# Rotary latent attention gated by a routed expert layer, with residual

A Trainium2 kernel in raw Bass, and a series of changes to it. Each change is traced through the code, then its result is given.

Each engine runs its own program: a `start`, 64 slots (eight batches of eight head pairs), and an `experts` phase inserted before slot 40. In the slots the tensor engine computes scores, transposed probabilities, values and outputs in PSUM banks, while the vector, scalar and Pool engines do row maxima, exponentials, scaling and rotary sums. Normalised token rows are turned in five groups (`TURNS`), split into high and low parts, and projected to latents and router logits. Tokens are scattered to `sorted_x` by expert, the expert layer runs tile by tile, and its result is gathered back as a gate that multiplies the attention output before `x` is added. Counting semaphores order everything across engines, and many buffers alternate between two halves.

## The inputs

The reference program's inputs, by name, type and shape:

~~~text
L0_attn_x: float32 [8, 256, 128]
L0_attn_wq: float32 [1024, 128]
L0_attn_w_kv_down: float32 [64, 128]
L0_attn_w_k_up: float32 [1024, 64]
L0_attn_w_v_up: float32 [1024, 64]
L0_attn_wo: float32 [128, 1024]
L0_ffn_gate_w: float32 [128, 8]
L0_ffn_gate_b: float32 [8]
L0_ffn_w1: float32 [8, 128, 512]
L0_ffn_b1: float32 [8, 512]
L0_ffn_w2: float32 [8, 512, 128]
L0_ffn_b2: float32 [8, 128]
~~~

## The kernel

This version passes the check below. Parts that the changes do not touch are left out, as marked.

~~~python
from contextlib import ExitStack
import numpy as np
import concourse.bass as bass
from concourse import mybir
F32 = mybir.dt.float32
F32R = mybir.dt.float32r
BF16 = mybir.dt.bfloat16
I32 = mybir.dt.int32
U32 = mybir.dt.uint32
ALU = mybir.AluOpType
ACT = mybir.ActivationFunctionType
X_AXIS = mybir.AxisListType.X
P = 128
B, S, C = 8, 256, 128
NT = B * S // P
H, HD = 16, 64
HALF = HD // 2
LAT = 64
NG = 4
HPG = H // NG
NP = H // 2
NI = 2 * NG
E, FF = 8, 512
FB = FF // P
TOP_K = 2
NR = NT + E - 2
FW = FF + FB
LN_EPS = 1e-5
NEG = -1e30
SW = P + S
NQ = 4
TQ = NT // NQ
QW = TQ * P
DW = LAT + E
LEAD = 5
G_LEAD = LEAD * NP
TURNS = ((0, 2), (2, 4), (4, 8), (8, 12), (12, 16))
W_PARTS = NG
TWO_J = 20
COUNT_SLOT = 18
SCATTER_SLOT = 22
GATHER_SLOT = G_LEAD + 3
GATHER_ORDER = (10, 11, 0, 1, 2, 3, 12, 13, 4, 5, 6, 7, 8, 9, 14, 15)
FINALS = {48: 0, 50: 5, 52: 1, 54: 2, 56: 3, 58: 6, 60: 4}
FINAL_ORDER = tuple(FINALS.values()) + (7,)
Z_PART = 18
def host_constants():
    f = np.float32
    inv = (f(1.0) / f(10000.0) ** (np.arange(0, HD, 2, dtype=f) / f(HD))).astype(f)
    ang = np.arange(S, dtype=f)[None, :] * np.tile(inv, HPG)[:, None]
# ... lines 51 to 53 left out
    return {
        "c_rot": np.stack([np.concatenate([cos, -sin], 1), np.concatenate([sin, cos], 1)], 1).astype(f),
        "c_ident": np.eye(P, dtype=f),
        "c_mask": np.where(k[None, :] > k[:, None], f(NEG), f(0.0)).astype(f),
        "c_before": (k[:, None] < k[None, :]).astype(f),
        "c_expert": np.broadcast_to(e, (P, NT, E)).astype(f),
        "c_excl": np.broadcast_to((e[None, :] < e[:, None]).astype(f), (P, E, E)).copy(),
        "c_incl": np.broadcast_to((e[None, :] <= e[:, None]).astype(f), (P, E, E)).copy(),
        "c_tile": np.broadcast_to(np.arange(NR, dtype=f)[:, None], (P, NR, E)).copy(),
    }
def wait(eng, s, v):
    if not isinstance(v, int) or v > 0:
        eng.wait_ge(s, v)
def build(nc, x, wqT, w_dgT, w_kupT, w_vup, woT, gate_b, w1, b1, w2, b2,
          c_rot, c_ident, c_mask, c_before, c_expert, c_excl, c_incl, c_tile, out):
    with ExitStack() as ctx:
        def sb(name, shape, dt=F32):
            return ctx.enter_context(nc.sbuf_tensor(name, shape, dt))
        def sem(name):
            return ctx.enter_context(nc.semaphore(name))
        bank = [ctx.enter_context(nc.psum_tensor(f"bank{i}", [P, 512], F32)) for i in range(8)]
        s_bank, t_bank, j_bank, w_bank, o_bank, y_bank = bank[0:2], bank[2:4], bank[4], bank[5], bank[6], bank[7]
        sorted_x = nc.dram_tensor("sorted_x", [NR * P, C], F32).ap()
        sorted_g = nc.dram_tensor("sorted_g", [NR * P, C], F32).ap()
# ... lines 78 to 109 left out
        ctxT = sb("ctxT", [P, NP, S])
        y_keep = sb("y_keep", [P, LEAD, 2 * C])
        gated = sb("gated", [P, 2 * C])
        res = sb("res", [P, 2, 2 * C])
        wdg = sb("wdg", [C, DW])
        wdg_h = sb("wdg_h", [C, DW], F32R)
# ... lines 116 to 155 left out
        NC_IN = 5
# ... lines 157 to 195 left out
        pos_ready = sem("pos_ready")
        tile_ready = sem("tile_ready")
        cnt_read = sem("cnt_read")
        scattered = sem("scattered")
        proj_done = sem("proj_done")
        rope_done = sem("rope_done")
        staged_ready = sem("staged_ready")
        qk_in = [sem(f"qk_in{i}") for i in range(NG)]
        scores_done = sem("scores_done")
        masked_ready = sem("masked_ready")
        exp_done = sem("exp_done")
        rden_ready = sem("rden_ready")
        probs_ready = [[sem(f"probs_ready{i}{k}") for k in range(2)] for i in range(2)]
        probsT_done = sem("probsT_done")
        probsT_ready = sem("probsT_ready")
        pv_done = sem("pv_done")
        ctx_ready = sem("ctx_ready")
        y_step = sem("y_step")
        y_read = sem("y_read")
        res_ready = sem("res_ready")
        out_done = [sem(f"out_done{i}") for i in range(2)]
        xs_in = sem("xs_in")
        xsT_done = sem("xsT_done")
        xsT_ready = sem("xsT_ready")
        h_done = sem("h_done")
        hid_ready = sem("hid_ready")
        w1_ready = sem("w1_ready")
        e_done = sem("e_done")
        z_ready = sem("z_ready")
        g_ready = sem("g_ready")
        g_out = sem("g_out")
        g_in = [sem(f"g_in{b}") for b in range(B)]
        rows = (slice(0, P), slice(P, SW))
        w_part = [slice(i * S, (i + 1) * S) for i in range(W_PARTS)]
        def program(start, slot, finish, experts):
            start()
            for g in range(B * NP):
                if g == G_LEAD:
                    finish(LEAD - 1)
                    experts()
                slot(g)
            finish(B - 1)
        def scaler(g, i, k):
            busy = SCATTER_SLOT <= g - 1 < SCATTER_SLOT + NT or GATHER_SLOT <= g - 1 < GATHER_SLOT + NT
            if g >= B * NP - 3:
                return ("vector", "pool")[i]
            return "pool" if k or not busy else ("vector", "scalar")[i]
        def take_turns(eng, g, i, k):
            if g and scaler(g - 1, i, k) != scaler(g, i, k):
                eng.wait_ge(probs_ready[i][k], g)
        def turned_to(u):
            t0, t1 = TURNS[u]
            return (bank[0], o_bank, w_bank, w_bank, w_bank)[u][:, 0:(t1 - t0) * P]
        def latents_to(u):
            t0, t1 = TURNS[u]
            return (bank[1], bank[0], w_bank, w_bank, w_bank)[u][0:DW, 0:(t1 - t0) * P]
        def tokens(u):
            return slice(TURNS[u][0] * P, TURNS[u][1] * P)
        def logits_at(u):
            return slice(0, QW) if u > 1 else tokens(u)
        def over_tiles(eng, step):
            step(-1, 1)
            step(0, 0)
            step(1, 1)
            with eng.Fori(1, NR // 2 - 1) as m:
                step(2 * m, 0)
                step(2 * m + 1, 1)
            step(NR - 2, 0)
            step(NR - 1, 1)
        def experts_of(engine, first, count):
            return nc.values_load_multi_w_load_instructions(
                tile_e[0:1, bass.ds(first, count)], engines=[engine], min_val=0, max_val=E - 1)[1]
        def has(t, lead):
            return not isinstance(t, int) or 0 <= t + lead < NR
        def bank_of(m):
            return bank[4 + m % 2] if m < NI or m - NI >= TWO_J else j_bank
        half_rows = [slice(HD * i, HD * i + HD) for i in range(2)]
        block = ctx.enter_context(nc.Block())
        def place_halves(eng, n, halves):
            for half in halves:
                for pair in range(2):
                    eng.dma_start(qk_sb[half::2, :, 2 * (n % NG) + pair, :],
                                  staged[HD * pair:HD * pair + HD, n % 2, half]).then_inc(qk_in[n % NG], 16)
        @block.sync
        def _(sp):
            def place(n, halves=(0, 1)):
                sp.wait_ge(staged_ready, 2 * n + 2)
                wait(sp, scores_done, 2 * n + 2 - NP)
                place_halves(sp, n, halves)
            def start():
                xv = x.rearrange("b (n p) c -> p (b n) c", p=P)
                def rows_in(u):
                    n = slice(*TURNS[u])
                    sp.dma_start(x_sb[:, n, :], xv[:, n, :]).then_inc(x_in[u], 16)
# ... lines 290 to 315 left out
                    sp.dma_start(w1_view[:, :, 0:FF], w1.rearrange("e c f -> c e f")).then_inc(f_in, 16)
                    sp.dma_start(w1_view[:, :, FF:FW], b1).then_inc(f_in, 16)
                elif k == 1:
                    for i in range(FB):
                        sp.dma_start(w2_sb[:, i], w2.rearrange("e (k p) c -> k p e c", p=P)[i]).then_inc(f_in, 16)
                else:
                    sp.dma_start(b2_all[:], b2.rearrange("e c -> (e c)").rearrange("(a n) -> a n", a=1)
                                 .broadcast_to([P, E * C])).then_inc(fb_in, 16)
                    sp.wait_ge(zero_ready, 1)
                    sp.dma_start(sorted_x.rearrange("(j p) c -> p j c", p=P),
                                 zeros.unsqueeze(1).broadcast_to([P, NR, C])).then_inc(zero_out, 16)
            def store(k):
                b = FINAL_ORDER[k]
                sp.wait_ge(res_ready, k + 1)
                sp.dma_start(out[b].rearrange("(n p) c -> p n c", p=P),
                             res[:, k % 2].rearrange("p (n c) -> p n c", c=C)).then_inc(out_done[k % 2], 16)
            def load(first, last):
                sp.dma_start(z[:, first:last, :],
                             sorted_x.rearrange("(j p) c -> p j c", p=P)[:, first:last, :]).then_inc(xs_in, 16)
            def slot(g):
                if g in FINALS:
                    store(FINAL_ORDER.index(FINALS[g]))
                if g == G_LEAD - 1:
                    sp.wait_ge(scattered, 16 * NT)
                    load(0, 4)
                    sp.wait_ge(xs_in, 16)
                    load(4, NR)
                if g % 2 and g + NI < B * NP:
                    place((g + NI) // 2)
                if g in (1, 3, 5):
                    expert_weights(g // 2)
            def finish(b):
                if b == B - 1:
                    store(B - 1)
            def experts():
                for q, n in enumerate((slice(0, Z_PART), slice(Z_PART, NR))):
                    sp.wait_ge(g_ready, q + 1)
                    sp.dma_start(sorted_g.rearrange("(j p) c -> p j c", p=P)[:, n, :], z[:, n, :]).then_inc(g_out, 16)
            program(start, slot, finish, experts)
            for i in range(2):
                sp.wait_ge(out_done[i], 16 * B // 2)
        @block.gpsimd
        def _(pool):
            def rotated(m):
                n = m // 2
                pool.wait_ge(rope_done, m + 1)
                if n >= 2:
                    pool.wait_ge(qk_in[(n - 2) % NG], 64 * ((n - 2) // NG + 1))
                pool.tensor_tensor(staged[:, n % 2, :, m % 2, :], rot_out[:, m % 2, :, 0:S], rot_out[:, m % 2, :, S:2 * S],
                                   op=ALU.add).then_inc(staged_ready, 1)
            def scale(g):
                for i in range(2):
                    for k, c in enumerate(rows):
                        if scaler(g, i, k) == "pool":
                            take_turns(pool, g, i, k)
                            pool.wait_ge(rden_ready, g + 1)
                            wait(pool, probsT_done, 2 * g - 3 + i)
                            pool.tensor_scalar(probs[:, g % 2, i, c], pexp[:, g % 2, i, c], rden[:, g % 2, i, k:k + 1],
                                               1.0, ALU.mult, ALU.mult).then_inc(probs_ready[i][k], 1)
            def scatter(n):
                if n == 0:
                    pool.wait_ge(zero_out, 16)
                    pool.wait_ge(pos_ready, 1)
                pool.indirect_dma_start(
                    out=sorted_x, out_offset=bass.IndirectOffsetOnAxis(ap=pos[:, n:n + 1], axis=0),
                    in_=xn[:, n, :], in_offset=None).then_inc(scattered, 16)
            def gather(n):
                pool.wait_ge(scattered, 16 * NT)
                pool.wait_ge(g_out, 32)
                pool.indirect_dma_start(
                    out=gate[:, n, :], out_offset=None, in_=sorted_g,
                    in_offset=bass.IndirectOffsetOnAxis(ap=pos[:, n:n + 1], axis=0)).then_inc(g_in[n // 2], 16)
            def rstd(u):
                n = slice(*TURNS[u])
                pool.wait_ge(var_ready, u + 1)
                pool.tensor_tensor(rstd_all[:, n], veps[:, n], halfneg[:, n], op=ALU.pow).then_inc(rstd_ready, 1)
            def key_low(i):
                c = w_part[i]
                pool.wait_ge(wk_high, i + 1)
                pool.tensor_tensor(wk_l[:, c], wkup[:, c], wk_h[:, c].bitcast(F32), op=ALU.subtract).then_inc(wk_low, 1)
            def start():
# ... lines 397 to 400 left out
                rstd(0)
                key_low(0)
                rstd(1)
                key_low(1)
                key_low(2)
                rotated(0)
                rotated(1)
                key_low(3)
                for m in range(2, 7):
                    rotated(m)
                scale(0)
                rotated(7)
            def slot(g):
                if g + 1 < B * NP and g != G_LEAD:
                    scale(g + 1)
                if g + NI < B * NP:
                    rotated(g + NI)
                if SCATTER_SLOT <= g < SCATTER_SLOT + NT:
                    scatter(g - SCATTER_SLOT)
                if GATHER_SLOT <= g < GATHER_SLOT + NT:
                    gather(GATHER_ORDER[g - GATHER_SLOT])
                if g in (1, 5, 9):
                    rstd(2 + g // 4)
            def experts():
                ids = [None] * 2
                def own_weights(t, i):
                    wait(pool, h_done, t - 1)
                    wait(pool, hid_ready, t - 1)
                    pool.tensor_copy(w1_own[:, i, :], w1_sb[:, bass.ds(ids[i] * FW, FW)]).then_inc(w1_ready, 1)
                def step(t, i):
                    if has(t, 2):
                        if i == 0:
                            ids[:] = experts_of(mybir.EngineType.Pool, t + 2, 2)
                        own_weights(t + 2, i)
                pool.wait_ge(tile_ready, 1)
                pool.wait_ge(f_in, 16 * (2 + FB))
                ids[:] = experts_of(mybir.EngineType.Pool, 0, 2)
                own_weights(0, 0)
                own_weights(1, 1)
                scale(G_LEAD + 1)
                step(0, 0)
                step(1, 1)
                with pool.Fori(1, NR // 2 - 1) as m:
                    step(2 * m, 0)
                    step(2 * m + 1, 1)
            program(start, slot, lambda b: None, experts)
        @block.vector
        def _(dve):
            step = [0]
            def then(ins):
                step[0] += 1
                ins.then_inc(dve_step, 1)
                dve.wait_ge(dve_step, step[0])
            def rotate(m):
                dve.wait_ge(proj_done, m + 1)
                wait(dve, staged_ready, m - 1)
                dve.tensor_tensor(rot_out[:, m % 2], bank_of(m)[:].unsqueeze(1).broadcast_to([P, 2, 2 * S]), rot[:],
                                  op=ALU.mult).then_inc(rope_done, 1)
            def row_max(g):
                dve.wait_ge(scores_done, g + 1)
                wait(dve, exp_done, 2 * g - 2)
                for i in range(2):
                    for k, c in enumerate(rows):
                        t = dve.tensor_tensor_reduce(masked[:, g % 2, i, c], s_bank[i][:, c], mask[:, c], -1.0, -NEG * 1e8,
                                                     ALU.add, ALU.min, negmax[:, g % 2, i, k:k + 1])
                    t.then_inc(masked_ready, 1)
            def denominators(g):
                dve.wait_ge(exp_done, 2 * g + 2)
                dve.reciprocal(rden[:, g % 2].rearrange("p i k -> p (i k)"),
                               rowsum[:, g % 2].rearrange("p i k -> p (i k)")).then_inc(rden_ready, 1)
            def scale(g):
                for i in range(2):
                    for k, c in enumerate(rows):
                        if scaler(g, i, k) == "vector":
                            take_turns(dve, g, i, k)
                            dve.wait_ge(rden_ready, g + 1)
                            wait(dve, probsT_done, 2 * g - 3 + i)
                            dve.tensor_scalar(probs[:, g % 2, i, c], pexp[:, g % 2, i, c], rden[:, g % 2, i, k:k + 1],
                                              None, ALU.mult).then_inc(probs_ready[i][k], 1)
            def stats(u, first=0, last=TQ):
                tiles = range(*TURNS[u])[first:last]
                dve.wait_ge(x_in[u], 16)
                for n in tiles:
                    m = dve.bn_stats(st6[:, n, :], x_sb[:, n, :])
                then(m)
                for n in tiles:
                    m = dve.bn_aggr(mv[:, n, :], st6[:, n, :])
                then(m)
            def variances(u):
                n = slice(*TURNS[u])
                dve.tensor_scalar(veps[:, n], mv[:, n, 1], LN_EPS, None, ALU.add).then_inc(var_ready, 1)
            def normalise(u):
                dve.wait_ge(rstd_ready, u + 1)
                for n in range(*TURNS[u]):
                    dve.tensor_scalar(xn[:, n, :], x_sb[:, n, :], mv[:, n, 0:1], rstd_all[:, n:n + 1],
                                      ALU.subtract, ALU.mult).then_inc(xn_ready, 1)
            def turned_low(u):
                dve.wait_ge(xT_high, u + 1)
                c = tokens(u)
                dve.tensor_tensor(xnT_l[:, c], turned_to(u), xnT_h[:, c].bitcast(F32), op=ALU.subtract).then_inc(xT_low, 1)
            def latents_low(u):
                dve.wait_ge(latT_high, u + 1)
                c = tokens(u)
                dve.tensor_tensor(latT[LAT:P, c], latents_to(u)[0:LAT, :], latT[0:LAT, c].bitcast(F32),
                                  op=ALU.subtract).then_inc(latT_low, 1)
            def logits(q):
                n = slice(q * TQ, (q + 1) * TQ)
                src = y_bank if q == 0 else w_bank
                dve.wait_ge(lat_copied, q + 1)
                if q == 0:
                    dve.wait_ge(gb_in, 16)
                dve.tensor_tensor(lg[:, n, :], src[:, TQ * LAT:TQ * DW].rearrange("p (n e) -> p n e", e=E),
                                  gb[:].unsqueeze(1).broadcast_to([P, TQ, E]), op=ALU.add).then_inc(lg_ready, 1)
            def best(q):
                dve.wait_ge(lg_ready, q + 1)
                for k in range(q * TQ, (q + 1) * TQ):
                    last = dve.max(top[:, k, :], lg[:, k, :])
                then(last)
            def best_at(q):
                for k in range(q * TQ, (q + 1) * TQ):
                    last = dve.max_index(topi[:, k, :], top[:, k, :], lg[:, k, :])
                then(last)
            def route_hot():
                then(dve.tensor_copy(topf[:], topi[:, :, 0:2]))
                then(dve.tensor_reduce(estar[:], topf[:], X_AXIS, ALU.max))
                dve.wait_ge(c_in, 16 * NC_IN)
                then(dve.tensor_tensor(hot[:], cex[:], estar[:].unsqueeze(2).broadcast_to([P, NT, E]), op=ALU.is_equal))
                dve.tensor_copy(hot16[:], hot[:]).then_inc(hot_ready, 1)
            def count_tiles():
                dve.wait_ge(cnt_read, 1)
                then(dve.tensor_scalar(cnt_i[:], counts[:, NT * E:], float(P - 1), None, ALU.add))
                then(dve.tensor_scalar(tiles_i[:], cnt_i[:], 7, None, ALU.arith_shift_right))
                then(dve.tensor_copy(tiles_f[:], tiles_i[:]))
            def first_tiles():
# ... lines 535 to 541 left out
            def places():
                then(dve.tensor_tensor(rank[:], rank[:], hot[:], op=ALU.mult))
                then(dve.tensor_reduce(place_f[:], rank[:], X_AXIS, ALU.add))
                dve.tensor_copy(pos[:], place_f[:]).then_inc(pos_ready, 1)
            def tile_experts():
                then(dve.tensor_tensor(cmp[:], cum[0:1, 1, :].unsqueeze(1).broadcast_to([1, NR, E]), ctile[:], op=ALU.is_le))
                then(dve.tensor_reduce(tef[:], cmp[:], X_AXIS, ALU.add))
                dve.tensor_scalar(tile_e[:], tef[:], float(E - 1), None, ALU.min).then_inc(tile_ready, 1)
            def weight_low(s_high, v, lo, hi, whole, k, s_low):
                dve.wait_ge(s_high, v)
                dve.scalar_tensor_tensor(out=lo, in0=whole, scalar=k, in1=hi.bitcast(F32), op0=ALU.mult,
                                         op1=ALU.subtract).then_inc(s_low, 1)
            def query_low(i):
                c = w_part[i]
                weight_low(wq_high, i + 1, wq_l[:, c], wq_h[:, c], wq_in[:, c], HD ** -0.5, wq_low)
            def start():
# ... lines 558 to 568 left out
                dve.wait_ge(rot_in, 16)
                rotate(0)
                query_low(1)
                turned_low(1)
                rotate(1)
                query_low(2)
                rotate(2)
                latents_low(1)
                rotate(3)
                query_low(3)
                rotate(4)
                rotate(5)
                dve.wait_ge(m_in, 32)
                dve.wait_ge(zero_ready, 2)
                row_max(0)
                rotate(6)
                row_max(1)
                denominators(0)
                rotate(7)
                logits(0)
            def take_y(b):
                dve.wait_ge(y_step, NP * b + NP)
                dve.tensor_copy(y_keep[:, b, :], y_bank[:, 0:2 * C]).then_inc(y_read, 1)
            def finalise(b):
                k = FINAL_ORDER.index(b)
                dve.wait_ge(g_in[b], 32)
                g2 = gate[:, 2 * b:2 * b + 2, :].rearrange("p n c -> p (n c)")
                if b >= LEAD:
                    dve.wait_ge(y_step, NP * b + NP)
                    m = dve.tensor_tensor(gated[:], y_bank[:, 0:2 * C], g2, op=ALU.mult)
                    m.then_inc(y_read, 1)
                    dve.wait_ge(y_read, b + 1)
                else:
                    then(dve.tensor_tensor(gated[:], y_keep[:, b, :], g2, op=ALU.mult))
                wait(dve, out_done[k % 2], 16 * (k // 2))
                dve.tensor_tensor(res[:, k % 2], gated[:], x_sb[:, 2 * b:2 * b + 2, :].rearrange("p n c -> p (n c)"),
                                  op=ALU.add).then_inc(res_ready, 1)
            def slot(g):
                if g % NP == 2 and 0 < g // NP < LEAD:
                    take_y(g // NP - 1)
                if g in FINALS and FINALS[g] >= LEAD:
                    finalise(FINALS[g])
                if g in (4, 8, 12):
                    turned_low(g // 4 + 1)
                if g in (5, 9, 13):
                    latents_low(g // 4 + 1)
                if g in (7, 11, 15):
                    logits(g // 4)
                if g + 2 < B * NP:
                    row_max(g + 2)
                if g + 1 < B * NP and g != G_LEAD:
                    denominators(g + 1)
                    scale(g + 1)
                if g == 0:
                    stats(2, 0, 2)
                if g == 1:
                    stats(2, 2, 4)
                    variances(2)
                if g == 2:
                    normalise(2)
                if g == 3:
                    best(0)
                    best_at(0)
                if g == 4:
                    stats(3, 0, 2)
                if g == 5:
                    stats(3, 2, 4)
                    variances(3)
                if g == 6:
# ... lines 638 to 652 left out
                if g == 14:
                    dve.wait_ge(c_in, 16 * NC_IN)
                    dve.tensor_copy(cbef16[:], cbef).then_inc(hot_ready, 1)
                if g == COUNT_SLOT - 1:
                    route_hot()
                if g == COUNT_SLOT + 1:
                    count_tiles()
                if g == COUNT_SLOT + 2:
                    first_tiles()
                if g == COUNT_SLOT + 3:
                    places()
                if g == COUNT_SLOT + 4:
                    tile_experts()
                if g in FINALS and FINALS[g] < LEAD:
                    finalise(FINALS[g])
                if g + NI < B * NP:
                    rotate(g + NI)
            def finish(b):
                if b == B - 1:
                    finalise(b)
                else:
                    dve.wait_ge(tile_ready, 1)
            def experts():
                def turned_rows(t, i):
                    dve.wait_ge(xsT_done, t + 1)
                    wait(dve, h_done, t - 1)
                    dve.tensor_copy(xsT[:, i, :], bank[i][:, 0:P]).then_inc(xsT_ready, 1)
                ids = [None] * 2
                dve.wait_ge(tile_ready, 1)
                dve.wait_ge(fb_in, 16)
                def step_of(t, i):
                    if has(t, 2):
                        turned_rows(t + 2, i)
                    if has(t, 0) and i == 0:
                        ids[:] = experts_of(mybir.EngineType.DVE, t, 2)
                    if has(t, 0):
                        dve.wait_ge(e_done, t + 1)
                        dve.tensor_tensor(z[:, bass.ds(t, 1), :].rearrange("p a c -> p (a c)"), bank[6 + i][:, 0:C],
                                          b2_all[:, bass.ds(ids[i] * C, C)], op=ALU.add).then_inc(z_ready, 1)
                turned_rows(0, 0)
                denominators(G_LEAD + 1)
                scale(G_LEAD + 1)
                take_y(LEAD - 1)
                over_tiles(dve, step_of)
            program(start, slot, finish, experts)
        @block.scalar
        def _(act):
            def exponentials(g, i):
                act.wait_ge(masked_ready, 2 * g + i + 1)
                for k, c in enumerate(rows):
                    wait(act, probs_ready[i][k], g - 1)
                    e = act.activation(pexp[:, g % 2, i, c], masked[:, g % 2, i, c], ACT.Exp,
                                       bias=negmax[:, g % 2, i, k:k + 1], scale=-1.0,
                                       accum_out=rowsum[:, g % 2, i, k:k + 1])
                e.then_inc(exp_done, 1)
            def scale(g):
                for i in range(2):
                    for k, c in enumerate(rows):
                        if scaler(g, i, k) == "scalar":
                            take_turns(act, g, i, k)
                            act.wait_ge(rden_ready, g + 1)
                            wait(act, probsT_done, 2 * g - 3 + i)
                            act.mul(probs[:, g % 2, i, c], pexp[:, g % 2, i, c],
                                    rden[:, g % 2, i, k:k + 1]).then_inc(probs_ready[i][k], 1)
            def turned_probs(g):
                wait(act, pv_done, g - 1)
                for i in range(2):
                    act.wait_ge(probsT_done, 2 * g + i + 1)
                    act.copy(probsT[:, g % 2, i, :], t_bank[i][:, 0:SW]).then_inc(probsT_ready, 1)
            def ctx_out(g):
                act.wait_ge(pv_done, g + 1)
                wait(act, y_step, g + 1 - NP)
                act.copy(ctxT[:, g % NP, :], o_bank[:, 0:S]).then_inc(ctx_ready, 1)
            def turned(u):
                act.wait_ge(xT_done, u + 1)
                act.copy(xnT_h[:, tokens(u)], turned_to(u)).then_inc(xT_high, 1)
            def latents_high(u):
                act.wait_ge(latT_done, u + 1)
                act.copy(latT[0:LAT, tokens(u)], latents_to(u)[0:LAT, :]).then_inc(latT_high, 1)
            def logits_out(u):
                act.wait_ge(latT_done, u + 1)
                wait(act, lat_turned, u - 1)
                act.copy(lgT[LAT:DW, logits_at(u)], latents_to(u)[LAT:DW, :]).then_inc(lgT_ready, 1)
            def latents_copied(q):
                src = y_bank if q == 0 else w_bank
                act.wait_ge(lat_turned, q + 1)
                act.copy(lat_all[:, q * TQ:(q + 1) * TQ, :].rearrange("p n l -> p (n l)"),
                         src[:, 0:TQ * LAT]).then_inc(lat_copied, 1)
            def query_high(i):
                c = w_part[i]
                act.wait_ge(wq_in_done[min(i, 1)], 16)
                act.mul(wq_h[:, c], wq_in[:, c], HD ** -0.5).then_inc(wq_high, 1)
            def key_high(i):
                c = w_part[i]
                act.wait_ge(wk_in[min(i, 1)], 16)
                act.copy(wk_h[:, c], wkup[:, c]).then_inc(wk_high, 1)
            def start():
                act.dma_start(wdg[:], w_dgT).then_inc(wd_in, 16)
                act.dma_start(ident[:], c_ident).then_inc(id_in, 16)
                act.dma_start(wkup[:, 0:S], w_kupT[:, 0:S]).then_inc(wk_in[0], 16)
                act.wait_ge(wd_in, 16)
                act.copy(wdg_h[:], wdg[:]).then_inc(wd_high, 1)
                query_high(0)
                key_high(0)
                act.wait_ge(id_in, 16)
                act.copy(eye2[0:LAT, :], ident[0:LAT, 0:LAT])
                act.copy(eye2[LAT:P, :], ident[LAT:P, LAT:P]).then_inc(eye_ready, 1)
                turned(0)
                latents_high(0)
                query_high(1)
                turned(1)
                key_high(1)
                query_high(2)
                key_high(2)
                act.wait_ge(staged_ready, 2)
                place_halves(act, 0, (1,))
                latents_high(1)
                query_high(3)
                key_high(3)
                logits_out(0)
                logits_out(1)
                latents_copied(0)
                exponentials(0, 0)
                exponentials(0, 1)
                act.wait_ge(vo_done, 1)
                for i in range(2):
                    act.copy(vo_sb[:, 4 * i:4 * i + 4, :].rearrange("p n c -> p (n c)"), bank[2 + i][:]).then_inc(vo_ready, 1)
            def slot(g):
                if g in (4, 8, 12):
                    turned(g // 4 + 1)
                if g in (5, 9, 13):
                    latents_high(g // 4 + 1)
                if g in (7, 11, 15):
                    latents_copied(g // 4)
                if g == COUNT_SLOT + 1:
                    act.wait_ge(cnt_done, 1)
                    act.copy(counts[:], w_bank[:, 0:(NT + 1) * E]).then_inc(cnt_read, 1)
                more = g + 1 < B * NP and g != G_LEAD
                if more:
                    exponentials(g + 1, 0)
                if g > 1 and g not in (G_LEAD, G_LEAD + 1):
                    ctx_out(g - 2)
                if more:
                    exponentials(g + 1, 1)
                if g == B * NP - 1:
                    ctx_out(g - 1)
                turned_probs(g)
                if more:
                    scale(g + 1)
                if g in (5, 9, 13):
                    logits_out(g // 4 + 1)
            def finish(b):
                g = NP * b + NP
                if g == G_LEAD:
                    ctx_out(g - 2)
                if g == G_LEAD:
                    exponentials(g + 1, 0)
                ctx_out(g - 1)
                if g == G_LEAD:
                    exponentials(g + 1, 1)
                    scale(g + 1)
            def experts():
                def step(t, i):
                    if has(t, 1):
                        act.wait_ge(h_done, t + 2)
                        wait(act, e_done, t)
                        o = 1 - i
                        for k in range(FB):
                            a = act.activation(hidT[:, o, k, :], bank[4 + o][:, k * P:(k + 1) * P], ACT.Gelu,
                                               bias=w1_own[:, o, FF + k:FF + k + 1])
                        a.then_inc(hid_ready, 1)
                over_tiles(act, step)
                for n in (slice(0, Z_PART), slice(Z_PART, NR)):
                    act.wait_ge(z_ready, n.stop)
                    act.activation(z[:, n, :], z[:, n, :], ACT.Silu, scale=float(TOP_K)).then_inc(g_ready, 1)
            program(start, slot, finish, experts)
        @block.tensor
        def _(pe):
            def split_matmul(o, lhs, rhs, start=True, stop=True):
                (lh, ll), (rh, rl) = lhs, rhs
                pe.matmul(o, lh, rh, start=start, stop=False)
                pe.matmul(o, lh, rl, start=False, stop=False)
                return pe.matmul(o, ll, rh, start=False, stop=stop)
            def project(m):
                b, n, g = m // NI, m % NI, m - NI
                wait(pe, rope_done, m if 0 <= g <= TWO_J else m - 1)
                if g == TWO_J + 1:
                    pe.wait_ge(cnt_read, 1)
# ... lines 841 to 849 left out
            def scores(g):
                p = g % NP
                if p % 2 == 0:
                    pe.wait_ge(qk_in[p // 2], 64 * (g // NP) + 64)
                wait(pe, masked_ready, 2 * g)
                for i, r in enumerate(half_rows):
                    pe.matmul(s_bank[i][:, P:SW], qk_sb[r, 0, p, P:S], qk_sb[r, 1, p, :], start=True, stop=True)
                for i, r in enumerate(half_rows):
                    m = pe.matmul(s_bank[i][:, 0:P], qk_sb[r, 0, p, 0:P], qk_sb[r, 1, p, 0:P], start=True, stop=True)
                m.then_inc(scores_done, 1)
            def turn(g):
                for i in range(2):
                    wait(pe, probsT_ready, 2 * g + i - 1)
                    for k in range(3):
                        if k < 2:
                            pe.wait_ge(probs_ready[i][k], g + 1)
                        t = pe.transpose(t_bank[i][:, k * P:(k + 1) * P], probs[:, g % 2, i, k * P:(k + 1) * P], ident[:])
                    t.then_inc(probsT_done, 1)
            def values(g):
                b = g // NP
                if g == G_LEAD:
                    pe.wait_ge(z_ready, NR)
                wait(pe, ctx_ready, g)
                pe.wait_ge(probsT_ready, 2 * g + 2)
                for i, r in enumerate(half_rows):
# ... lines 875 to 878 left out
            def output(g):
                b, p = g // NP, g % NP
                if p == 0:
                    wait(pe, y_read, b)
                if g == 0:
                    pe.wait_ge(lg_ready, 1)
# ... lines 885 to 889 left out
            def turn_rows(u):
                if u == 2:
                    pe.wait_ge(rope_done, NI)
                elif u > 2:
                    pe.wait_ge(lat_copied, u - 1)
# ... lines 895 to 899 left out
            def latents(u):
                if u == 0:
                    pe.wait_ge(wd_low, 1)
                pe.wait_ge(xT_low, u + 1)
                c = tokens(u)
                split_matmul(latents_to(u), (wdg_h[:], wdg_l[:]), (xnT_h[:, c], xnT_l[:, c])).then_inc(latT_done, 1)
# ... lines 906 to 940 left out
            def start():
# ... lines 942 to 971 left out
                pe.wait_ge(lat_copied, 1)
            def slot(g):
                if g + 2 < B * NP:
                    scores(g + 2)
                if g + NI < B * NP:
                    project(g + NI)
                if g < B * NP - 2:
                    turn(g)
                if g in (3, 7, 11):
                    turn_rows(g // 4 + 2)
                if g in (4, 8, 12):
                    latents(g // 4 + 1)
                if g in (6, 10, 14):
                    turn_latents(g // 4)
                if g == COUNT_SLOT:
                    count_tokens()
                if g > 1 and g not in (G_LEAD, G_LEAD + 1):
                    output(g - 2)
                if g > 0 and g != G_LEAD:
                    values(g - 1)
                if g >= B * NP - 2:
                    turn(g)
            def turn_tile(t, i):
                wait(pe, xsT_ready, t - 1)
                pe.transpose(bank[i][:, 0:P], z[:, t, :], ident[:]).then_inc(xsT_done, 1)
            def finish(b):
                g = NP * b + NP
                output(g - 2)
                values(g - 1)
                if g == G_LEAD:
                    pe.wait_ge(masked_ready, 2 * G_LEAD + 4)
                    pe.wait_ge(xs_in, 16)
                    turn_tile(0, 0)
                output(g - 1)
            def experts():
                pe.wait_ge(tile_ready, 1)
                pe.wait_ge(f_in, 16 * (2 + FB))
                pe.wait_ge(rope_done, NI * (LEAD + 1))
                ids = [None] * 2
                def step(t, i):
                    o = 1 - i
                    if has(t, 1):
                        pe.wait_ge(xsT_ready, t + 2)
                        pe.wait_ge(w1_ready, t + 2)
                        wait(pe, hid_ready, t)
                        for k in range(FB):
                            m = pe.matmul(bank[4 + o][:, k * P:(k + 1) * P], w1_own[:, o, k * P:(k + 1) * P], xsT[:, o, :],
                                          start=True, stop=True)
                        m.then_inc(h_done, 1)
                    if has(t, 2):
                        turn_tile(t + 2, i)
                    if has(t, 0) and i == 0:
                        ids[:] = experts_of(mybir.EngineType.PE, t, 2)
                    if has(t, 0):
                        e = ids[i]
                        pe.wait_ge(hid_ready, t + 1)
                        if t == 1:
                            pe.wait_ge(xs_in, 32)
                            pe.wait_ge(y_read, LEAD)
                        wait(pe, z_ready, t - 1)
                        for k in range(FB):
                            m = pe.matmul(bank[6 + i][:, 0:C], hidT[:, i, k, :],
                                          w2_sb[:, k, :, :].rearrange("p e c -> p (e c)")[:, bass.ds(e * C, C)],
                                          start=(k == 0), stop=(k == FB - 1))
                        m.then_inc(e_done, 1)
                for t in range(-1, NR):
                    step(t, t % 2)
            program(start, slot, finish, experts)
def kernel(**inputs):
    import concourse.bacc as bacc
    from concourse.bass_utils import run_bass_kernel_spmd
    g = {k: np.asarray(v) for k, v in inputs.items()}
    by_half = lambda w: w.reshape(NG, HPG, 2, HALF, -1).transpose(4, 0, 2, 1, 3).reshape(w.shape[1], H * HD)
    arrays = {
        "x": g["L0_attn_x"],
        "wqT": by_half(g["L0_attn_wq"]),
        "w_dgT": np.concatenate([g["L0_attn_w_kv_down"].T, g["L0_ffn_gate_w"]], 1),
        "w_kupT": np.tile(by_half(g["L0_attn_w_k_up"]), (2, 1)),
# ... lines 1050 to 1060 left out
    aps = {k: nc.dram_tensor(f"in_{k}", v.shape, mybir.dt.from_np(v.dtype), kind="ExternalInput").ap()
           for k, v in arrays.items()}
    out = nc.dram_tensor("out", (B, S, C), F32, kind="ExternalOutput").ap()
# ... lines 1064 to 1067 left out
~~~

## The check

Each version is built for the chip and then run in the instruction-level simulator with its race detector on. The run must end, and the outputs must be finite and agree with the reference within bounds. A version can fail by a data race (a PSUM bank conflict among them), a semaphore race, a deadlock, NaN or inf, wrong values, a read of memory that it has not written, or a refusal by the build. The simulator fills memory that was never written with NaN and refuses most reads of bytes that still belong to an earlier tile.

## Change 1, to the kernel above

~~~diff
--- before.py
+++ after.py
@@ -619,6 +619,8 @@
                 if g + 1 < B * NP and g != G_LEAD:
                     denominators(g + 1)
                     scale(g + 1)
+                if g + NI < B * NP:
+                    rotate(g + NI)
                 if g == 0:
                     stats(2, 0, 2)
                 if g == 1:
@@ -665,13 +667,12 @@
                     tile_experts()
                 if g in FINALS and FINALS[g] < LEAD:
                     finalise(FINALS[g])
-                if g + NI < B * NP:
-                    rotate(g + NI)
             def finish(b):
                 if b == B - 1:
                     finalise(b)
                 else:
-                    dve.wait_ge(tile_ready, 1)
+                    denominators(G_LEAD + 1)
+                    scale(G_LEAD + 1)
             def experts():
                 def turned_rows(t, i):
                     dve.wait_ge(xsT_done, t + 1)
@@ -690,8 +691,6 @@
                         dve.tensor_tensor(z[:, bass.ds(t, 1), :].rearrange("p a c -> p (a c)"), bank[6 + i][:, 0:C],
                                           b2_all[:, bass.ds(ids[i] * C, C)], op=ALU.add).then_inc(z_ready, 1)
                 turned_rows(0, 0)
-                denominators(G_LEAD + 1)
-                scale(G_LEAD + 1)
                 take_y(LEAD - 1)
                 over_tiles(dve, step_of)
             program(start, slot, finish, experts)
~~~

The change runs `rotate(g + NI)` earlier in the vector engine's `slot`, and moves `denominators(G_LEAD + 1)` and `scale(G_LEAD + 1)` from `experts` into `finish`, replacing a wait on `tile_ready`. Two things are to be checked: whether `proj_done` can reach each `rotate`'s count without the vector work now behind it, and whether `exp_done` can reach the count `denominators(G_LEAD + 1)` needs before `turned_rows(0, 0)` runs.

`rotate(m)` waits for `proj_done` at `m + 1`, raised by `project(g + NI)` in tensor `slot(g)`. In that slot only `scores(g + 2)` stands before that call; its `qk_in` count rests on `rotate(g + 3)` and earlier ones, and its `masked_ready` count 2g + 4 comes from `row_max(g + 1)` in vector slot g − 1. `project` asks for `rope_done` of at most g + 8, given by `rotate(g + 7)` in slot g − 1, and at g = 21 for `cnt_read`, raised in scalar slot 19. The tensor calls that need the work now behind `rotate` come later: `normalise(2)` is in slot 2, `turn_rows(2)` in slot 3. Each `proj_done` count is reached.

`denominators(41)` waits for `exp_done` 84. Scalar `finish` runs both `exponentials(41, i)`, needing `masked_ready` 84 from `row_max(41)` in slot 39 and `probs_ready` 40 from `scale(39)`. Its `ctx_out(39)` needs `pv_done` 40 from `values(39)`, which precedes `turn_tile(0, 0)`. So 84 comes without `turned_rows(0, 0)`. `probs_ready` 40 also frees the `rden` half. `scaler` gives "pool" four times at 41, so the vector `scale` issues nothing, and `experts` keeps `dve.wait_ge(tile_ready, 1)` before it reads `tile_e`.

Verdict: it passes the check.

Result: the version passed the check.

## Change 2, to the kernel above

~~~diff
--- before.py
+++ after.py
@@ -413,14 +413,17 @@
             def slot(g):
                 if g + 1 < B * NP and g != G_LEAD:
                     scale(g + 1)
-                if g + NI < B * NP:
-                    rotated(g + NI)
                 if SCATTER_SLOT <= g < SCATTER_SLOT + NT:
                     scatter(g - SCATTER_SLOT)
                 if GATHER_SLOT <= g < GATHER_SLOT + NT:
                     gather(GATHER_ORDER[g - GATHER_SLOT])
+                if g + NI < B * NP:
+                    rotated(g + NI)
                 if g in (1, 5, 9):
                     rstd(2 + g // 4)
+            def finish(b):
+                if b == LEAD - 1:
+                    scale(G_LEAD + 1)
             def experts():
                 ids = [None] * 2
                 def own_weights(t, i):
@@ -437,13 +440,12 @@
                 ids[:] = experts_of(mybir.EngineType.Pool, 0, 2)
                 own_weights(0, 0)
                 own_weights(1, 1)
-                scale(G_LEAD + 1)
                 step(0, 0)
                 step(1, 1)
                 with pool.Fori(1, NR // 2 - 1) as m:
                     step(2 * m, 0)
                     step(2 * m + 1, 1)
-            program(start, slot, lambda b: None, experts)
+            program(start, slot, finish, experts)
         @block.vector
         def _(dve):
             step = [0]
~~~

In the Pool program, the change issues `scatter` and `gather` before `rotated(g + NI)` in `slot`, and moves `scale(G_LEAD + 1)` from `experts` into a new `finish`. Two things are to be checked: whether `pos_ready` and `g_out` can reach their counts without the `rotated` call now behind them, and whether `rden_ready` can reach `G_LEAD + 2` before `own_weights(0, 0)` raises `w1_ready`.

`scatter(0)` in Pool slot 22 waits for `pos_ready`, raised by `places()` in vector slot 21, before that slot's `rotate(29)`. The last `rotate` ahead of it is `rotate(28)`, which needs `staged_ready` 27, that is `rotated(26)` from Pool slot 18. By slot 22 Pool has issued `rotated(29)`, so `rotated(30)` is not needed. The gathers start in slot 43 and wait for `g_out` 32. The sync engine issues both of those stores in `experts()`, before slot 40, on `g_ready` counts that the scalar engine raises in its own `experts`, and its last `place` before that, `place(23)`, needs `staged_ready` 48 from `rotated(47)` in Pool slot 39. `rotated(51)` is not needed either.

`scale(41)` waits for `rden_ready` 42, raised by `denominators(41)` after `turned_rows(0, 0)`. That call needs `xsT_done` 1 from `turn_tile(0, 0)` in tensor `finish`, in front of the `w1_ready` waits of `experts`; its `xs_in` 16 needs the scatters of slots 22 to 37. `exp_done` 84 comes from scalar `finish` and `row_max(41)` of slot 39. `probsT_done` 79 and 80 come from `turn(39)`. None of these needs `own_weights(0, 0)`, so both places hold.

Verdict: it passes the check.

Result: the version passed the check.

## Change 3, to the kernel above

~~~diff
--- before.py
+++ after.py
@@ -213,7 +213,7 @@
         y_step = sem("y_step")
         y_read = sem("y_read")
         res_ready = sem("res_ready")
-        out_done = [sem(f"out_done{i}") for i in range(2)]
+        out_done = sem("out_done")
         xs_in = sem("xs_in")
         xsT_done = sem("xsT_done")
         xsT_ready = sem("xsT_ready")
@@ -328,7 +328,7 @@
                 b = FINAL_ORDER[k]
                 sp.wait_ge(res_ready, k + 1)
                 sp.dma_start(out[b].rearrange("(n p) c -> p n c", p=P),
-                             res[:, k % 2].rearrange("p (n c) -> p n c", c=C)).then_inc(out_done[k % 2], 16)
+                             res[:, k % 2].rearrange("p (n c) -> p n c", c=C)).then_inc(out_done, 16)
             def load(first, last):
                 sp.dma_start(z[:, first:last, :],
                              sorted_x.rearrange("(j p) c -> p j c", p=P)[:, first:last, :]).then_inc(xs_in, 16)
@@ -352,8 +352,7 @@
                     sp.wait_ge(g_ready, q + 1)
                     sp.dma_start(sorted_g.rearrange("(j p) c -> p j c", p=P)[:, n, :], z[:, n, :]).then_inc(g_out, 16)
             program(start, slot, finish, experts)
-            for i in range(2):
-                sp.wait_ge(out_done[i], 16 * B // 2)
+            sp.wait_ge(out_done, 16 * B)
         @block.gpsimd
         def _(pool):
             def rotated(m):
@@ -600,7 +599,7 @@
                     dve.wait_ge(y_read, b + 1)
                 else:
                     then(dve.tensor_tensor(gated[:], y_keep[:, b, :], g2, op=ALU.mult))
-                wait(dve, out_done[k % 2], 16 * (k // 2))
+                wait(dve, out_done, 16 * (k - 1))
                 dve.tensor_tensor(res[:, k % 2], gated[:], x_sb[:, 2 * b:2 * b + 2, :].rearrange("p n c -> p (n c)"),
                                   op=ALU.add).then_inc(res_ready, 1)
             def slot(g):
~~~

The change replaces the two `out_done` semaphores with one that all stores increment, and makes `finalise` wait for `16 * (k - 1)` and the sync engine for `16 * B`. Two things are to be checked: whether `out_done` at `16 * (k - 1)` proves that store `k - 2` has finished reading `res[:, k % 2]`, and whether the last wait covers every store to `out`.

`FINAL_ORDER` begins 0, 5, 1, so the stores with k = 0, 1 and 2 belong to slots 48, 50 and 52. `store(k)` waits only for `res_ready` at `k + 1`. For k = 0 and k = 1 the new vector wait is for −16 and 0, which `wait` drops, so `store(1)` may be issued while `store(0)` still reads `res[:, 0]`. At k = 2 `finalise` waits for `out_done` 16 and then writes `res[:, 0]`.

The Trainium skill, page "DMA: Bandwidth & Descriptors", states that a DMA's 16 increments come from engines that finish independently, and that with two DMAs in flight on one semaphore the later one's increments can fill the earlier one's count. So 16 may include increments from `store(1)`, with part of `store(0)` outstanding. The count does not prove that store k − 2 has left the buffer: a semaphore race, and on a chip `res[:, 0]` can be overwritten under the store.

The last wait is for `16 * B` = 128. Eight stores give 8 × 16 = 128 increments, so that wait does cover every store.

Verdict: it fails with a semaphore race.

Result: the version failed with a semaphore race.

~~~text
SemaphoreRace: DVE (I-2394) waits for semaphore $171 out_done >= 16, which can be met by SP (I-253) (incremented it to 16) and also by SP (I-261) (incremented it to 32): on hardware the wait may pass after either.
~~~
